# A change to a kernel

A Trainium2 kernel in Tile for eight cores. Each change is traced through the code before it is run; then its result is given, and at the end why.

## The inputs

From the reference program:

~~~python
kernel_name = 'mk_vit_tower_d1_tok_img256_4c2545'
~~~

The reference program's inputs, by name, type and shape, before any split over the cores:

~~~text
x: bfloat16 [16, 3, 512, 512]
L0_tok_W: bfloat16 [256, 768]
L0_tok_b: bfloat16 [256]
L0_attn_w_qkv: bfloat16 [256, 768]
L0_attn_w_out: bfloat16 [256, 256]
L0_attn_b_out: bfloat16 [256]
L0_attn_kan_a: bfloat16 [256]
L0_attn_kan_b: bfloat16 [256]
L0_ffn_sW1: bfloat16 [256, 256]
L0_ffn_sb1: bfloat16 [256]
L0_ffn_sW2: bfloat16 [256, 128]
L0_ffn_sb2: bfloat16 [128]
L0_ffn_sW3: bfloat16 [128, 256]
L0_ffn_sb3: bfloat16 [256]
L0_ffn_eW1: bfloat16 [4, 256, 128]
L0_ffn_eb1: bfloat16 [4, 128]
L0_ffn_eW2: bfloat16 [4, 128, 64]
L0_ffn_eb2: bfloat16 [4, 64]
L0_ffn_eW3: bfloat16 [4, 64, 256]
L0_ffn_eb3: bfloat16 [4, 256]
L0_ffn_gW: bfloat16 [256, 4]
L0_ffn_gb: bfloat16 [4]
~~~

## The kernel

This version passes the check below. Parts that the changes do not touch are left out, as marked.

~~~python
import itertools
from collections import deque
import numpy as np
# ... lines 4 to 13 stand in the diff
PSUM = bass.MemoryType.PSUM
NTOK = 1024
CW = 512
CSC = 65536.0 / (4.0 * np.pi)
WSC = 16.0
MR = 1.5 * 2.0**23 * 2048.0
SINSC = float(2.0 * np.pi / 65536.0 * (1.0 - 1e-6))
PSC = 32.0 ** -0.5
# ... lines 22 to 24 left out
def _consts():
    ru = np.zeros((128, 4, 2, 128), np.float32)
    rv = np.zeros((128, 4, 64), np.float32)
    for j in range(4):
# ... lines 29 to 39 left out
        for c in range(64):
            rv[64, j, c] = -1538.0 if (c % 8) < 4 else -1536.0
    rr = np.zeros((128, 2, 32), np.float32)
# ... lines 43 to 45 left out
    mask = np.zeros((128, 4, 8), np.float32)
    for p in range(128):
        mask[p, p // 32, :] = 1.0
    rep = np.zeros((16, 2, 128), np.float32)
    for i in range(16):
        for t in range(2):
            for g in range(4):
                rep[i, t, g * 32 + t * 16 + i] = 1.0
    ident = np.zeros((128, 2, 256), np.float32)
    for p in range(128):
        ident[p, 0, p] = 1.0
        ident[p, 1, 128 + p] = 1.0
# ... lines 58 to 64 stand in the diff
        if p >= 64:
            mag[0, 2, p] = 3074.0
    isl = np.zeros((128, 1), np.float32)
    for p in range(128):
        isl[p] = 1.0 if 32 <= p < 64 else 0.0
    tri = np.tile((np.arange(4)[None, :] < np.arange(4)[:, None]).astype(np.float32).reshape(1, 16), (128, 4))
# ... lines 71 to 77 stand in the diff
class K:
    def __init__(self, tc, ins, out, dev):
        self.tc, self.nc, self.ins, self.out, self.dev = tc, tc.nc, ins, out, dev
        self.lag = deque()
    def pa(self):
# ... lines 83 to 88 stand in the diff
                self.lag.popleft()()
    def setup(self):
        nc, ins, C = self.nc, self.ins, self.const
        cs = _consts()
        shapes = dict(ident=BF16, mag=F16, ru=F16, rv=F16, rr=BF16, mask=F32, rep=BF16, sel=BF16)
        self.t = t = {n: C.tile(list(cs[n].shape), d, name="c_" + n) for n, d in shapes.items()}
        def table(n, eng):
            eng.dma_start(out=t[n][:], in_=nc.inline_tensor(cs[n], name="tab_" + n)[:, :])
        with self.tc.sbuf_pool(name="wtmp", bufs=1) as W:
            wn = W.tile([128, 2, 768], BF16, name="wn")
            wq = W.tile([128, 2, 768], BF16, name="wq")
# ... lines 100 to 106 stand in the diff
            table("mag", nc.scalar)
            table("ru", nc.scalar)
            table("rv", nc.scalar)
            ab = W.tile([16, 2, 8, 2], BF16, name="ab")
            for n, k in enumerate(("L0_attn_kan_a", "L0_attn_kan_b")):
                nc.sync.dma_start(out=ab[:, n, :, :].rearrange("p q r -> p (q r)"),
# ... lines 113 to 119 stand in the diff
            self.ones256 = C.tile([128, 128], BF16, name="ones256")
            nc.vector.memset(self.ones256[:], 1.0 / 256.0)
            self.ones32 = C.tile([128, 32], BF16, name="ones32")
# ... lines 123 to 129 stand in the diff
            self.lncs = C.tile([128, 1], F32, name="lncs")
            nc.vector.memset(self.lncs[:], float(np.log(CSC / WSC)))
            self.wq = C.tile([128, 2, 256], F16, name="wq")
            self.wkd = C.tile([128, 2, 4, 2, 2, 32], F16, name="wkd")
            self.wk = C.tile([128, 2, 256], F16, name="wk")
            self.wv = C.tile([128, 2, 256], F16, name="wv")
            self.wks = C.tile([128, 2, 2, 4, 3, 4, 8], F16, name="wks")
            nc.vector.memset(self.wks[:], 0.0)
            warm = W.tile([128, 512], BF16, name="warm")
            nc.vector.memset(warm[:], 0.0)
# ... lines 140 to 146 stand in the diff
            idn = self.id3[:, 0, 0:128]
            for q in range(4):
                ps = self.pd()
                pb = ps[:].bitcast(BF16).rearrange("p (x t f) -> p x t f", x=4, t=2)
                for x in range(4):
# ... lines 152 to 159 stand in the diff
                        self.wkd[:, et, :, :, m, :].rearrange("p h j d -> p (h j) d"),
                        wq[:, et, 256:512].rearrange("p (h d) -> p h d", d=32), WSC)
                for tt in range(2):
                    for x in range(2):
                        nc.vector.tensor_scalar_mul(
                            self.wks[:, et, tt, :, x, :, :].rearrange("p s j r -> p j s r"),
                            wq[:, et, 256 + 128 * tt:256 + 128 * tt + 128].rearrange("p (j s r) -> p j s r", j=4, s=4), WSC)
                for tt in range(2):
                    nc.vector.tensor_scalar_mul(
                        self.wk[:, et, 128 * tt:128 * tt + 128].rearrange("p (s j r) -> p j s r", s=4, j=4),
                        wq[:, et, 256 + 128 * tt:256 + 128 * tt + 128].rearrange("p (j s r) -> p j s r", j=4, s=4), -WSC)
            for et in range(2):
                nc.vector.tensor_scalar_mul(self.wv[:, et, :], wq[:, et, 512:768], WSC)
                nc.vector.tensor_scalar_mul(self.wq[:, et, :], wq[:, et, 0:256], WSC)
            self.kan_weights(ab, W)
    def setup2(self):
        nc, ins, C = self.nc, self.ins, self.const
        todo = []
        def vec(name, pat, shape):
            b = C.tile(shape, BF16, name="b_" + name)
# ... lines 180 to 188 left out
        self.wo = wload("wo", ins["L0_attn_w_out"][:, :].rearrange("(t p) k -> p t k", p=128), [128, 2, 256])
# ... lines 190 to 195 left out
        self.sw1 = wload("sw1", ins["L0_ffn_sW1"][:, :].rearrange("(t p) k -> p t k", p=128), [128, 2, 256])
        self.sw2 = wload("sw2", ins["L0_ffn_sW2"][:, :].rearrange("(t p) k -> p t k", p=128), [128, 2, 128])
        self.sw3 = wload("sw3", ins["L0_ffn_sW3"][:, :], [128, 256])
        self.ew1 = C.tile([128, 4, 2, 128], BF16, name="ew1")
        self.ew2 = C.tile([128, 4, 64], BF16, name="ew2")
        self.ew3 = C.tile([128, 2, 256], BF16, name="ew3")
# ... lines 202 to 205 left out
        self.gw = wload("gw", ins["L0_ffn_gW"][:, :].rearrange("(t p) k -> p t k", p=128), [128, 2, 4])
        self.gb = wload("gb", ins["L0_ffn_gb"][:].rearrange("(o k) -> o k", o=1), [1, 4])
        self.b3 = C.tile([5, 256], BF16, name="b3")
# ... lines 209 to 212 left out
    def kan_weights(self, ab, W):
        nc, ins, C = self.nc, self.ins, self.const
        if True:
# ... lines 216 to 230 left out
            ps = self.pd()
            for tA in range(2):
                nc.tensor.matmul(ps[:, 0:16], lhsT=self.t["rep"][:, 128 * tA:128 * tA + 128],
                                 rhs=gc[:, tA, :, :, :].rearrange("p c b q -> p (c b q)"),
                                 start=(tA == 0), stop=(tA == 1))
            self.wT = C.tile([128, 2, 32], BF16, name="wT")
            mk = self.t["mask"][:, 0:32].rearrange("p (g v) -> p g v", g=4)
# ... lines 238 to 272 stand in the diff
        if not have:
            nc.gpsimd.tensor_copy(hb, h)
# ... lines 275 to 281 stand in the diff
            nc.vector.tensor_tensor(hc[:, et, 0:n], h[:, et, :], pm[:, 0:n], ALU.subtract)
            if fast:
                nc.scalar.activation(sq[:, et, 0:n], hc[:, et, 0:n], ACTF.Square)
            else:
                nc.vector.tensor_tensor(sq[:, et, 0:n], hc[:, et, 0:n], hc[:, et, 0:n], ALU.mult)
        for _ in range(3):
# ... lines 288 to 294 stand in the diff
        rs = lv
        if bias is None:
            nc.scalar.activation(rs[:, 0:n], lv[:, 0:n], ACTF.Exp, scale=-0.5)
        else:
            nc.scalar.activation(rs[:, 0:n], lv[:, 0:n], ACTF.Exp, scale=-0.5, bias=bias[:])
        yield
        self.lnout = hc, rs
    def ln1(self, b, c, fast, hb=None):
        nc, wk = self.nc, self.work
        sl = slice(CW * c, CW * c + CW)
        have = hb is not None
        if not have:
            hb = wk.tile([128, 2, CW], BF16, name="hb", bufs=2)
        yield from self.ln(self.h[b][:, :, sl], hb[:], CW, self.lncs, fast, have)
        hc, rs = self.lnout
        xn = wk.tile([128, 2, CW], F16, name="xn", bufs=2)
        for et in range(2):
            nc.vector.tensor_tensor(xn[:, et, :], hc[:, et, :], rs[:], ALU.mult)
        self.xn[b, c] = xn
        yield
    def kproj_direct(self, b, c):
        nc, wk = self.nc, self.work
        sl = slice(CW * c, CW * c + CW)
        xn = self.xn[b, c]
        ck = self.t["mag"][:, 256:352]
        for t in range(2):
# ... lines 321 to 328 stand in the diff
                nc.vector.scalar_tensor_tensor(self.ys[t][0:96, s, sl], y, self.isl[0:96, 0:1], hi[0:96, :], ALU.mult, ALU.subtract)
                yield
    def kproj(self, b, c, fast):
        nc, wk = self.nc, self.work
        sl = slice(CW * c, CW * c + CW)
        xn = self.xn[b, c]
        engs = [nc.sync, nc.gpsimd] if fast else [nc.sync]
        n = 0
# ... lines 337 to 344 stand in the diff
            nc.vector.tensor_scalar(hi[:], y, MR, MR, ALU.add, ALU.subtract)
            nc.vector.tensor_tensor(lo[:], hi[:], y, ALU.subtract)
            ys = self.ys[t]
            for s in range(4):
                for x, q in ((0, hi), (1, lo)):
                    engs[n % len(engs)].dma_start(out=ys[32 * x:32 * x + 32, s, sl], in_=q[32 * s:32 * s + 32, :])
                    n += 1
            yield
    def qv(self, b, c, fast):
        nc = self.nc
        sl = slice(CW * c, CW * c + CW)
        xn = self.xn[b, c]
# ... lines 357 to 363 stand in the diff
                for m in range(2):
                    r = 64 * (j % 2) + 32 * m
                    nc.sync.dma_start(out=self.qz[b][r:r + 32, 4 * t + j, sl], in_=qc[32 * j:32 * j + 32, :])
            yield
        for p2 in range(2):
            ps = self.pd()
# ... lines 370 to 377 stand in the diff
        nc = self.nc
        sl = slice(CW * c, CW * c + CW)
        xn = self.xn[b, c]
        for hp2 in range(2):
            pc = self.pa()
            for i in range(2):
# ... lines 384 to 391 stand in the diff
            yield
    def sin_tile(self, pp, name, bufs):
        o = self.uvp.tile([128, 2, CW], BF16, name=name, bufs=bufs)
        y = pp[:].bitcast(I16).rearrange("p (h n s) -> p h n s", h=2, s=2)[:, :, :, 0]
        self.nc.scalar.activation(o[:], y, ACTF.Sin, scale=SINSC)
        return o
    def kan(self, b):
        nc = self.nc
        ru = self.t["ru"][:].rearrange("p (j k f) -> p j k f", j=4, k=2)
        rv = self.t["rv"][:].rearrange("p (j f) -> p j f", j=4)
        rr = self.t["rr"][:].rearrange("p (s f) -> p s f", s=2)
        def T(P, st, g, jj, m):
            v, u = st["v"], st["u"]
            Tt = self.pd()
            for sp in range(2):
                for k in range(2):
                    q = 64 * sp + 32 * k
                    nc.tensor.matmul(Tt[q:q + 32, :], lhsT=self.wT[:, m, :], rhs=u[sp, k][:, jj, :],
                                     start=True, stop=True, tile_position=(0, q))
            z = self.zp.tile([128, CW], BF16, name="z")
# ... lines 412 to 424 left out
        for c in range(2):
            sl = slice(CW * c, CW * c + CW)
            for hp in range(4):
                t, j0 = hp // 2, 2 * (hp % 2)
                ys = self.ys[t]
                blk = {}
                for g in range(2):
# ... lines 432 to 452 left out
                    self.lag.append(lambda blk=blk, st=st, g=g, hp=hp, sl=sl: R(blk, st, g, hp, sl))
    def attn(self, b):
        nc = self.nc
        def AV(blk, p, kt, t):
            if kt == 0:
                blk["av"] = self.pd()
            av = blk["av"]
            for hl in range(2):
                for jj in range(2):
                    j = 2 * hl + jj
                    h = 4 * t + j
                    nc.tensor.matmul(av[32 * j:32 * j + 32, 0:256], lhsT=self.vt[b][:, kt, 32 * h:32 * h + 32], rhs=p[:, jj, hl, :],
                                     start=(kt == 0), stop=(kt == 7), tile_position=(0, 32 * j), skip_group_check=True)
            for hl in range(2):
                for jj in range(2):
                    j = 2 * hl + jj
                    nc.tensor.matmul(av[32 * j:32 * j + 32, 256:512], lhsT=self.ones32[:], rhs=p[:, jj, hl, :],
                                     start=False, stop=(kt == 7), tile_position=(0, 32 * j), skip_group_check=True)
            if kt == 7:
# ... lines 472 to 482 stand in the diff
                    for hl in range(2):
                        for jj in range(2):
                            for ct in range(4):
                                nc.tensor.matmul(S[32 * ct:32 * ct + 32, 512 * jj + 256 * hl:512 * jj + 256 * hl + 256],
                                                 lhsT=self.kT[b][:, 2 * t + hl, 128 * kt + 32 * ct:128 * kt + 32 * ct + 32],
                                                 rhs=self.qz[b][:, 2 * (2 * t + hl) + jj, qs],
                                                 start=(hl == 0), stop=True, tile_position=(0, 32 * ct), skip_group_check=True)
                    p = self.ptp.tile([128, 2, 2, 256], BF16, name="pt")
                    nc.scalar.activation(p[:].rearrange("p j h q -> p (j h q)"), S[:], ACTF.Exp, scale=PSC)
                    self.pump(2 if len(self.lag) > 1 else 1)
                    self.lag.append(lambda blk=blk, p=p, kt=kt, t=t: AV(blk, p, kt, t))
                    yield
    def ffn(self, b, off, N, fast=False):
        nc, wk = self.nc, self.work
        nt = N // 128
        sl = slice(off, off + N)
        h2 = wk.tile([128, 2, CW], F32, name="h2")
        hb2 = wk.tile([128, 2, CW], BF16, name="hb", bufs=2)
# ... lines 501 to 507 stand in the diff
        hc, rs = self.lnout
        xn = wk.tile([128, 2, CW], BF16, name="xn2")
        for et in range(2):
            nc.vector.tensor_tensor(xn[:, et, 0:N], hc[:, et, 0:N], rs[:, 0:N], ALU.mult)
        yield
        yield
        pg = self.pd()
# ... lines 515 to 521 stand in the diff
        def small(name, shape, d=F32):
            return wk.tile(shape, d, name=name)
        def bc(a):
            return a[:].rearrange("p (n o) -> p n o", o=1).to_broadcast([128, nt, 4])
        mx = small("mx", [128, nt])
        V.tensor_reduce(mx[:], g3, AX.X, ALU.max)
        ex = small("ex", [128, nt, 4])
        V.tensor_tensor(ex[:], g3, bc(mx), ALU.subtract)
        yield
        nc.scalar.activation(ex[:], ex[:], ACTF.Exp)
        sm = small("sm", [128, nt])
        V.tensor_reduce(sm[:], ex[:], AX.X, ALU.add)
        V.reciprocal(sm[:], sm[:])
        pr = small("pr", [128, nt, 4])
        V.tensor_tensor(pr[:], ex[:], bc(sm), ALU.mult)
        cnt = small("cnt", [128, nt, 4])
        gt = small("gt", [128, 4 * nt, 4])
        eq = small("eq", [128, 4 * nt, 4])
        for n in range(nt):
# ... lines 541 to 544 left out
        tri = self.t["mask"][:, 33:97].rearrange("p (n e) -> p n e", e=4)[:, 0:4 * nt, :]
        V.tensor_tensor(eq[:], eq[:], tri, ALU.mult)
        V.tensor_tensor(gt[:], gt[:], eq[:], ALU.add)
        V.tensor_reduce(cnt[:].rearrange("p n e -> p (n e)"), gt[:], AX.X, ALU.add)
        V.tensor_scalar(cnt[:], cnt[:], 1.5, None, ALU.is_lt)
        V.tensor_reduce(mx[:], pr[:], AX.X, ALU.max)
        V.tensor_tensor(pr[:], pr[:], bc(mx), ALU.subtract)
        yield
        yield
        nc.scalar.activation(pr[:], pr[:], ACTF.Exp)
        yield "PRE"
        V.tensor_tensor(pr[:], pr[:], cnt[:], ALU.mult)
        V.tensor_reduce(sm[:], pr[:], AX.X, ALU.add)
        V.reciprocal(sm[:], sm[:])
        wt = small("wtt", [128, nt, 5], BF16)
        nc.gpsimd.memset(wt[:], 1.0)
        V.tensor_tensor(wt[:, :, 0:4], pr[:], bc(sm), ALU.mult)
        yield
        pt = self.pd()
        ptb = pt[:].bitcast(BF16)
# ... lines 565 to 584 stand in the diff
            else:
                V.tensor_scalar(e1[:, 0:N], pe1[:, 0:N], self.eb1[:, e:e + 1], 0.0, ALU.add, ALU.max)
            e1s.append(e1)
            yield
# ... lines 589 to 595 stand in the diff
        for r in range(2):
# ... lines 597 to 603 stand in the diff
            nc.tensor.matmul(pw[:, 0:N], lhsT=self.t["sel"][:, 128 * r:128 * r + 128], rhs=wT[:, 0:N], start=True, stop=True)
            V.tensor_tensor(g2[:, r, 0:N], pw[:, 0:N], e2[:, 0:N], ALU.mult)
            yield
        yield
# ... lines 608 to 622 stand in the diff
                nc.scalar.copy(dst, ps[:].rearrange("p (i f) -> p i f", i=2))
            else:
                V.tensor_copy(dst, ps[:].rearrange("p (i f) -> p i f", i=2))
            yield
    def exp_table(self):
        self.nc.scalar.preload_act_table_set("natural_log_exp_and_others")
    def drive(self, main, fillers, rate):
        acc, n = 0.0, 0
        pending = list(fillers)
        for _ in main:
            n += 1
            acc += rate
            while acc >= 1.0:
                acc -= 1.0
                for f in pending:
                    if f[0] <= n:
                        try:
                            next(f[1])
                        except StopIteration:
                            pending.remove(f)
                        break
# ... lines 644 to 649 stand in the diff
            if x == mark:
                return
    def flush(self):
        while self.lag:
            self.pump()
    def run(self):
# ... lines 656 to 658 left out
        with (P("const", 1) as self.const, P("pers", 1) as pers, P("big", 2) as self.big,
              Q("psa", 2) as self.psa, Q("psd", 4) as self.psd):
            self.xt, self.xn = {}, {}
            t8 = lambda n: pers.tile([128, 4, NTOK], BF16, name=n)
            self.h = [pers.tile([128, 2, NTOK], F32, name=f"h{b}") for b in range(2)]
            self.vt = [pers.tile([128, 8, 256], BF16, name=f"vt{b}") for b in range(2)]
# ... lines 665 to 670 stand in the diff
                  tc.manual_schedule(engines={mybir.EngineType.PE, mybir.EngineType.Activation})):
                run = lambda *gs: [None for g in gs for _ in g]
                ch = itertools.chain
                self.exp_table()
# ... lines 675 to 722 stand in the diff
    body(tc, ins, outs[0])
~~~

## The check

Each version is built for the chip and then run in the instruction-level simulator with its race detector on. The run must end, and the outputs must be finite and agree with the reference within bounds. A version can fail by a data race, a semaphore race, a deadlock, NaN or inf, wrong values, a read of memory that it has not written, or a refusal by the build. The simulator fills memory that was never written with NaN and refuses most reads of bytes that still belong to an earlier tile. Tile gives a tile its slot at its first write; tiles of one tag take their slots in the order in which the code first writes them, while other ready work may be reordered; a deadlock over slots is found when the kernel is built.

## Change 1, to the kernel above

~~~diff
--- before.py
+++ after.py
@@ -4,10 +4,12 @@
 import ml_dtypes
 import concourse.tile as tile
 from concourse import bass, mybir
+from concourse.kernels.custom_comms.mesh import tile_mesh_allgather_device
 F32 = mybir.dt.float32
 BF16 = mybir.dt.bfloat16
 F16 = mybir.dt.float16
 I16 = mybir.dt.int16
+I32 = mybir.dt.int32
 ACTF = mybir.ActivationFunctionType
 ALU = mybir.AluOpType
 AX = mybir.AxisListType
@@ -58,7 +60,8 @@
     sel = np.zeros((5, 2, 128), np.float32)
     for e in range(4):
         sel[e, e // 2, (e % 2) * 64:(e % 2) * 64 + 64] = 1.0
-    mag = np.full((1, 3, 128), 3072.0, np.float32)
+    mag = np.zeros((128, 3, 128), np.float32)
+    mag[0] = 3072.0
     for p in range(128):
         if (p // 32) % 2 == 0:
             mag[0, 1, p] = 3076.0
@@ -71,7 +74,7 @@
     mask = np.concatenate([mask.reshape(128, 32), isl, tri], axis=1)
     h = np.float16
     bf = ml_dtypes.bfloat16
-    return dict(ident=ident.reshape(128, 512).astype(bf), mag=mag.reshape(1, 384).astype(h),
+    return dict(ident=ident.reshape(128, 512).astype(bf), mag=mag.reshape(128, 384).astype(h),
                 ru=ru.reshape(128, 1024).astype(h), rv=rv.reshape(128, 256).astype(h), rr=rr.reshape(128, 64).astype(bf),
                 mask=mask.astype(np.float32), rep=rep.reshape(16, 256).astype(bf),
                 sel=sel.reshape(5, 256).astype(bf))
@@ -83,6 +86,11 @@
         return self.psa.tile([128, 1024], F32, name="pa")
     def pd(self):
         return self.psd.tile([128, 512], F32, name="pd")
+    def mm(self, out, lhsT, rhs, start, stop):
+        for ct in range(lhsT.shape[-1] // 32):
+            c = slice(32 * ct, 32 * ct + 32)
+            self.nc.tensor.matmul(out[c], lhsT=lhsT[:, c], rhs=rhs, start=start, stop=stop,
+                                  tile_position=(0, 32 * ct), skip_group_check=True)
     def pump(self, n=1):
         for _ in range(n):
             if self.lag:
@@ -100,7 +108,7 @@
             tokb = W.tile([128, 2], BF16, name="tokb")
             table("ident", nc.sync)
             nc.scalar.dma_start(out=wn[:], in_=ins["L0_tok_W"][:, :].rearrange("(t p) k -> p t k", p=128))
-            self.load_x(0)
+            self.load_x(0, 0, [nc.sync, nc.scalar])
             with nc.allow_non_contiguous_dma("small bias vectors"):
                 nc.scalar.dma_start(out=tokb[:], in_=ins["L0_tok_b"][:].rearrange("(t p) -> p t", p=128))
             nc.sync.dma_start(out=wq[:], in_=ins["L0_attn_w_qkv"][:, :].rearrange("(t p) k -> p t k", p=128))
@@ -113,7 +121,7 @@
                                   in_=ins[k][:].rearrange("(i w) -> i w", i=16))
             for n in ("rep", "mask", "rr"):
                 table(n, nc.sync)
-            self.load_x(1)
+            self.load_x(0, 1, [nc.sync])
             for q in range(2):
                 nc.gpsimd.memset(self.ys[q][64:96, :, CW:], -8192.0)
             self.id3 = t["ident"][:].rearrange("p (t f) -> p t f", t=2)
@@ -123,7 +131,7 @@
             nc.vector.memset(self.ones32[:], 1.0)
             self.onesr = C.tile([1, 128], BF16, name="onesr")
             nc.vector.memset(self.onesr[:], 1.0)
-            self.row4096 = C.tile([1, 512], F16, name="row4096")
+            self.row4096 = C.tile([128, 512], F16, name="row4096")
             nc.vector.memset(self.row4096[:], 4096.0)
             self.epst = C.tile([128, 1], F32, name="epst")
             nc.vector.memset(self.epst[:], EPS)
@@ -140,7 +148,7 @@
             ps = self.pd()
             for _ in range(9):
                 nc.tensor.matmul(ps[:], lhsT=self.ones256[:], rhs=warm[:], start=True, stop=True)
-            self.wt = C.tile([128, 16, 2, 128], BF16, name="wt")
+            self.wt = C.tile([128, 8, 2, 128], BF16, name="wt")
             nc.vector.memset(self.wt[:, :, :, :].rearrange("p x t f -> p (x t f)")[32:64, :], 0.0)
             self.tokb = C.tile([128, 2], F32, name="f_tokb")
             nc.vector.tensor_copy(self.tokb[:], tokb[:])
@@ -152,8 +160,9 @@
                     for et in range(2):
                         src = wn[:, et, :].rearrange("p (r x) -> p x r", x=16)[:, 4 * q + x, :]
                         nc.tensor.transpose(pb[0:48, x, et, :], src, idn)
-                nc.vector.tensor_copy(self.wt[0:48, 4 * q:4 * q + 4, :, :], pb[0:48, :, :, :])
-                nc.scalar.copy(self.wt[64:112, 4 * q:4 * q + 4, :, :], pb[0:48, :, :, :])
+                p4 = pb.rearrange("p (i o) t f -> p i o t f", o=2)
+                nc.vector.tensor_copy(self.wt[0:48, 2 * q:2 * q + 2, :, :], p4[0:48, :, 0, :, :])
+                nc.scalar.copy(self.wt[64:112, 2 * q:2 * q + 2, :, :], p4[0:48, :, 1, :, :])
             for et in range(2):
                 for m in range(2):
                     nc.vector.tensor_scalar_mul(
@@ -238,35 +247,31 @@
             for m in range(2):
                 src = ps[:, 8 * m:8 * m + 8].rearrange("p (o v) -> p o v", o=1).to_broadcast([128, 4, 8])
                 nc.vector.tensor_tensor(self.wT[:, m, :].rearrange("p (g v) -> p g v", g=4), mk, src, ALU.mult)
-    def load_x(self, b):
-        nc = self.nc
+    def load_x(self, b, c, engs):
         xt = self.big.tile([128, 16, 512], BF16, name="big")
         x = self.ins["x"]
-        for half in range(2):
-            for c in range(3):
-                src = x[b, c, 256 * half:256 * half + 256, :].rearrange("(n y) w -> y n w", y=16)
-                eng = nc.scalar if (half == 1 and b == 0) else nc.sync
-                eng.dma_start(out=xt[64 * half + 16 * c:64 * half + 16 * c + 16, :, :], in_=src)
-        self.xt[b] = xt
-    def embed(self, b, hb=None):
+        n = 0
+        for ch in range(3):
+            src = x[b, ch, 256 * c:256 * c + 256, :].rearrange("(n y) w -> y n w", y=16)
+            for r, w in ((16 * ch, 0), (64 + 16 * ch, 1)):
+                engs[n % len(engs)].dma_start(out=xt[r:r + 16, :, 0:512 - w], in_=src[:, :, w:])
+                n += 1
+            if ch == 0:
+                engs[-1].dma_start(out=xt[48:64, :, :], in_=src)
+        self.xt[b, c] = xt
+    def embed(self, b, c, hb=None):
         nc = self.nc
-        xt = self.xt[b]
+        xt = self.xt[b, c]
+        sl = slice(CW * c, CW * c + CW)
         for et in range(2):
-            ps = [self.pd(), self.pd()]
-            for px in range(16):
-                for half in range(2):
-                    r = slice(64 * half, 64 * half + 48)
-                    nc.tensor.matmul(ps[half][:].rearrange("p (n w) -> p n w", n=16),
-                                     lhsT=self.wt[r, px, et, :],
-                                     rhs=xt[r, :, :].rearrange("p n (w x) -> p n w x", x=16)[:, :, :, px],
-                                     start=(px == 0), stop=(px == 15))
-                if px % 4 == 3:
-                    yield
-            for half in range(2):
-                sl = slice(CW * half, CW * half + CW)
-                nc.vector.tensor_scalar_add(self.h[b][:, et, sl], ps[half][:], self.tokb[:, et:et + 1])
-                if hb is not None:
-                    nc.scalar.activation(hb[half][:, et, :], ps[half][:], ACTF.Identity, bias=self.tokb[:, et:et + 1])
+            ps = self.pd()
+            for i in range(8):
+                self.mm(ps[:].rearrange("p (n w) -> p n w", n=16), self.wt[0:112, i, et, :],
+                        xt[0:112, :, :].rearrange("p n (w x) -> p n w x", x=16)[:, :, :, 2 * i], i == 0, i == 7)
+                yield
+            if hb is not None:
+                nc.scalar.activation(hb[:, et, :], ps[:], ACTF.Identity, bias=self.tokb[:, et:et + 1])
+            nc.vector.tensor_scalar_add(self.h[b][:, et, sl], ps[:], self.tokb[:, et:et + 1])
         yield
     def ln(self, h, hb, n, bias, fast, have=False):
         nc, wk = self.nc, self.work
@@ -275,7 +280,7 @@
             yield
         pm = self.pd()
         for et in range(2):
-            nc.tensor.matmul(pm[:, 0:n], lhsT=self.ones256[:], rhs=hb[:, et, :], start=(et == 0), stop=(et == 1))
+            self.mm(pm[:, 0:n], self.ones256[:], hb[:, et, :], et == 0, et == 1)
         hc = wk.tile([128, 2, CW], F32, name="hc")
         sq = wk.tile([128, 2, CW], BF16, name="sq")
         for et in range(2):
@@ -288,7 +293,7 @@
             yield
         pv = self.pd()
         for et in range(2):
-            nc.tensor.matmul(pv[:, 0:n], lhsT=self.ones256[:], rhs=sq[:, et, 0:n], start=(et == 0), stop=(et == 1))
+            self.mm(pv[:, 0:n], self.ones256[:], sq[:, et, 0:n], et == 0, et == 1)
         yield
         lv = wk.tile([128, CW], F32, name="lv")
         nc.scalar.activation(lv[:, 0:n], pv[:, 0:n], ACTF.Ln, bias=self.epst[:])
@@ -321,8 +326,9 @@
             for s in range(4):
                 ps = self.pd()
                 for et in range(2):
-                    nc.tensor.matmul(ps[0:96, :], lhsT=self.wks[:, et, t, s, :, :, :].rearrange("p x j r -> p (x j r)"), rhs=xn[:, et, :], start=(et == 0), stop=False)
-                nc.tensor.matmul(ps[0:96, :], lhsT=ck, rhs=self.row4096[:], start=False, stop=True)
+                    self.mm(ps[0:96, :], self.wks[:, et, t, s, :, :, :].rearrange("p x j r -> p (x j r)"), xn[:, et, :], et == 0, False)
+                    yield
+                self.mm(ps[0:96, :], ck, self.row4096[:], False, True)
                 y = ps[0:96, :].bitcast(I16).rearrange("p (n s) -> p n s", s=2)[:, :, 0]
                 hi = wk.tile([128, CW], F16, name="hi", bufs=2)
                 nc.vector.tensor_scalar(hi[0:96, :], y, MR, MR, ALU.add, ALU.subtract)
@@ -337,8 +343,9 @@
         for t in range(2):
             ps = self.pd()
             for et in range(2):
-                nc.tensor.matmul(ps[:], lhsT=self.wk[:, et, 128 * t:128 * t + 128], rhs=xn[:, et, :], start=(et == 0), stop=False)
-            nc.tensor.matmul(ps[:], lhsT=self.t["mag"][:, 0:128], rhs=self.row4096[:], start=False, stop=True)
+                self.mm(ps[:], self.wk[:, et, 128 * t:128 * t + 128], xn[:, et, :], et == 0, False)
+                yield
+            self.mm(ps[:], self.t["mag"][:, 0:128], self.row4096[:], False, True)
             y = ps[:].bitcast(I16).rearrange("p (n s) -> p n s", s=2)[:, :, 0]
             hi = wk.tile([128, CW], F16, name="hi", bufs=2)
             lo = wk.tile([128, CW], F16, name="lo", bufs=2)
@@ -357,7 +364,8 @@
         for t in range(2):
             ps = self.pd()
             for et in range(2):
-                nc.tensor.matmul(ps[:], lhsT=self.wq[:, et, 128 * t:128 * t + 128], rhs=xn[:, et, :], start=(et == 0), stop=(et == 1))
+                self.mm(ps[:], self.wq[:, et, 128 * t:128 * t + 128], xn[:, et, :], et == 0, et == 1)
+                yield
             qc = self.work.tile([128, CW], BF16, name="qc", bufs=2)
             nc.vector.tensor_scalar_mul(qc[:], ps[:], 1.0 / CSC)
             for j in range(4):
@@ -370,8 +378,8 @@
             for i in range(2):
                 kt = 2 * p2 + i
                 for et in range(2):
-                    nc.tensor.matmul(ps[:, 256 * i:256 * i + 256], lhsT=xn[:, et, 128 * kt:128 * kt + 128],
-                                     rhs=self.wv[:, et, :], start=(et == 0), stop=(et == 1))
+                    self.mm(ps[:, 256 * i:256 * i + 256], xn[:, et, 128 * kt:128 * kt + 128], self.wv[:, et, :], i == 0 and et == 0, et == 1)
+                yield
             nc.vector.tensor_scalar_mul(self.vt[b][:, 4 * c + 2 * p2:4 * c + 2 * p2 + 2, :], ps[:].rearrange("p (i f) -> p i f", i=2), 1.0 / CSC)
             yield
     def mc(self, b, c):
@@ -384,8 +392,8 @@
                 hp = 2 * hp2 + i
                 o = pc[:, CW * i:CW * i + CW]
                 for et in range(2):
-                    nc.tensor.matmul(o, lhsT=self.wkd[:, et, hp, :, :, :].rearrange("p j m d -> p (j m d)"), rhs=xn[:, et, :], start=(et == 0), stop=False)
-                nc.tensor.matmul(o, lhsT=self.t["mag"][:, 128:256], rhs=self.row4096[:], start=False, stop=True)
+                    self.mm(o, self.wkd[:, et, hp, :, :, :].rearrange("p j m d -> p (j m d)"), xn[:, et, :], et == 0, False)
+                self.mm(o, self.t["mag"][:, 128:256], self.row4096[:], False, True)
             y = pc[:].bitcast(I16).rearrange("p (h n s) -> p h n s", h=2, s=2)[:, :, :, 0]
             nc.scalar.activation(self.kT[b][:, 2 * hp2:2 * hp2 + 2, sl], y, ACTF.Sin, scale=SINSC)
             self.pump()
@@ -472,11 +480,13 @@
                 rc = self.work.tile([128, 256], F32, name="rc")
                 nc.vector.reciprocal(rc[:], av[:, 256:512])
                 nc.vector.tensor_tensor(self.oT[b][:, t, blk["qs"]], av[:, 0:256], rc[:], ALU.mult)
+                nc.vector.tensor_reduce(self.fl[b][:, blk["n"]:blk["n"] + 1], rc[:], AX.X, ALU.max)
+                nc.vector.tensor_reduce(self.fl[b][:, 8 + blk["n"]:9 + blk["n"]], av[:, 256:512], AX.X, ALU.max)
         self.exp_table()
         for qc in range(4):
             qs = slice(256 * qc, 256 * qc + 256)
             for t in range(2):
-                blk = {"qs": qs}
+                blk = {"qs": qs, "n": 2 * qc + t}
                 for kt in range(8):
                     ks = slice(128 * kt, 128 * kt + 128)
                     S = self.pa()
@@ -501,7 +511,8 @@
         for et in range(2):
             ps = self.pd()
             for t in range(2):
-                nc.tensor.matmul(ps[:, 0:N], lhsT=self.wo[:, t, 128 * et:128 * et + 128], rhs=self.oT[b][:, t, sl], start=(t == 0), stop=(t == 1))
+                self.mm(ps[:, 0:N], self.wo[:, t, 128 * et:128 * et + 128], self.oT[b][:, t, sl], t == 0, t == 1)
+                yield
             nc.vector.scalar_tensor_tensor(h2[:, et, 0:N], ps[:, 0:N], self.bout[:, et:et + 1], self.h[b][:, et, sl], ALU.add, ALU.add)
         yield
         yield from self.ln(h2[:, :, 0:N], hb2[:, :, 0:N], N, None, fast)
@@ -515,7 +526,7 @@
         g3 = pg[:, 0:4 * nt].rearrange("p (n e) -> p n e", n=nt)
         for n in range(nt):
             for et in range(2):
-                nc.tensor.matmul(g3[:, n, :], lhsT=xn[:, et, 128 * n:128 * n + 128], rhs=self.gw[:, et, :], start=(et == 0), stop=False)
+                nc.tensor.matmul(g3[:, n, :], lhsT=xn[:, et, n:N:nt], rhs=self.gw[:, et, :], start=(et == 0), stop=False)
             nc.tensor.matmul(g3[:, n, :], lhsT=self.onesr[:], rhs=self.gb[:], start=False, stop=True)
         yield
         V = nc.vector
@@ -565,20 +576,20 @@
         for n in range(nt):
             nc.tensor.transpose(ptb[0:5, 128 * n:128 * n + 128], wt[:, n, :], self.id3[:, 0, 0:128])
         wT = small("wTt", [5, CW], BF16)
-        V.tensor_copy(wT[:, 0:N], ptb[0:5, 0:N])
+        V.tensor_copy(wT[:, 0:N].rearrange("e (p n) -> e n p", n=nt), ptb[0:5, 0:N].rearrange("e (n p) -> e n p", n=nt))
         yield
         s1 = wk.tile([128, 2, CW], BF16, name="s1")
         for q in range(2):
             ps = self.pd()
             for et in range(2):
-                nc.tensor.matmul(ps[:, 0:N], lhsT=self.sw1[:, et, 128 * q:128 * q + 128], rhs=xn[:, et, 0:N], start=(et == 0), stop=(et == 1))
+                self.mm(ps[:, 0:N], self.sw1[:, et, 128 * q:128 * q + 128], xn[:, et, 0:N], et == 0, et == 1)
             V.tensor_scalar(s1[:, q, 0:N], ps[:, 0:N], self.sb1[:, q:q + 1], 0.0, ALU.add, ALU.max)
             yield
         e1s = []
         for e in range(4):
             pe1 = self.pd()
             for et in range(2):
-                nc.tensor.matmul(pe1[:, 0:N], lhsT=self.ew1[:, e, et, :], rhs=xn[:, et, 0:N], start=(et == 0), stop=(et == 1))
+                self.mm(pe1[:, 0:N], self.ew1[:, e, et, :], xn[:, et, 0:N], et == 0, et == 1)
             e1 = wk.tile([128, CW], BF16, name="e1", bufs=4)
             if fast:
                 nc.scalar.activation(e1[:, 0:N], pe1[:, 0:N], ACTF.Relu, bias=self.eb1[:, e:e + 1])
@@ -589,7 +600,7 @@
         s2 = wk.tile([128, CW], BF16, name="s2")
         ps = self.pd()
         for q in range(2):
-            nc.tensor.matmul(ps[:, 0:N], lhsT=self.sw2[:, q, :], rhs=s1[:, q, 0:N], start=(q == 0), stop=(q == 1))
+            self.mm(ps[:, 0:N], self.sw2[:, q, :], s1[:, q, 0:N], q == 0, q == 1)
         V.tensor_scalar(s2[:, 0:N], ps[:, 0:N], self.sb2[:, 0:1], 0.0, ALU.add, ALU.max)
         yield
         g2 = wk.tile([128, 2, CW], BF16, name="g2")
@@ -597,7 +608,9 @@
             pe2 = self.pd()
             for q in range(2):
                 e = 2 * r + q
-                nc.tensor.matmul(pe2[64 * q:64 * q + 64, 0:N], lhsT=self.ew2[:, e, :], rhs=e1s[e][:, 0:N], start=True, stop=True, tile_position=(0, 64 * q))
+                for k in range(2):
+                    nc.tensor.matmul(pe2[64 * q + 32 * k:64 * q + 32 * k + 32, 0:N], lhsT=self.ew2[:, e, 32 * k:32 * k + 32], rhs=e1s[e][:, 0:N],
+                                     start=True, stop=True, tile_position=(0, 64 * q + 32 * k))
             e2 = wk.tile([128, CW], BF16, name="e2")
             V.tensor_scalar(e2[:, 0:N], pe2[:, 0:N], self.eb2[:, r:r + 1], 0.0, ALU.add, ALU.max)
             pw = self.pd()
@@ -608,15 +621,16 @@
         for n2 in range(nt // 2):
             ps = self.pd()
             for i in range(2):
-                n = 2 * n2 + i
-                ts_ = slice(128 * n, 128 * n + 128)
+                ts_ = slice(2 * n2 + i, N, nt)
                 o = ps[:, 256 * i:256 * i + 256]
-                nc.tensor.matmul(o, lhsT=s2[:, ts_], rhs=self.sw3[:], start=True, stop=False)
+                self.mm(o, s2[:, ts_], self.sw3[:], i == 0, False)
                 for r in range(2):
-                    nc.tensor.matmul(o, lhsT=g2[:, r, ts_], rhs=self.ew3[:, r, :], start=False, stop=False)
+                    self.mm(o, g2[:, r, ts_], self.ew3[:, r, :], False, False)
+                yield
                 for et in range(2):
-                    nc.tensor.matmul(o[:, 128 * et:128 * et + 128], lhsT=hb2[:, et, ts_], rhs=self.id3[:, 0, 0:128], start=False, stop=False)
-                nc.tensor.matmul(o, lhsT=wT[:, ts_], rhs=self.b3[:], start=False, stop=True)
+                    self.mm(o[:, 128 * et:128 * et + 128], hb2[:, et, ts_], self.id3[:, 0, 0:128], False, False)
+                nc.tensor.matmul(o, lhsT=wT[:, ts_], rhs=self.b3[:], start=False, stop=True, skip_group_check=True)
+                yield
             r0 = off // 128 + 2 * n2
             dst = self.res[b][:, r0:r0 + 2, :]
             if fast:
@@ -644,6 +658,56 @@
         for f in pending:
             for _ in f[1]:
                 pass
+    def flag(self, b):
+        nc, wk = self.nc, self.work
+        mx = wk.tile([128, 1], F32, name="flm")
+        nc.vector.tensor_reduce(mx[:], self.fl[b][:], AX.X, ALU.max)
+        bad = wk.tile([128, 1], BF16, name="flb")
+        nc.vector.tensor_scalar(bad[:], mx[:], 1e18, None, ALU.is_gt)
+        yield
+        ps = self.pd()
+        nc.tensor.matmul(ps[0:32, 0:1], lhsT=self.ones32[:], rhs=bad[:], start=True, stop=True, tile_position=(0, 0))
+        cnt = wk.tile([1, 1], I32, name="flc")
+        nc.vector.tensor_copy(cnt[:], ps[0:1, 0:1])
+        self.cnt = cnt
+        yield
+    def guard(self, b, chunks):
+        rv = self.nc.values_load(self.cnt[0:1, 0:1], min_val=0, max_val=128)
+        with self.tc.If(rv > 0):
+            self.attn_max(b)
+            for off, N in chunks:
+                for _ in self.ffn(b, off, N):
+                    pass
+    def attn_max(self, b):
+        nc, wk = self.nc, self.work
+        for h in range(8):
+            for qt in range(8):
+                qs = slice(128 * qt, 128 * qt + 128)
+                S = self.pa()
+                for k in range(2):
+                    nc.tensor.matmul(S[:, 512 * k:512 * k + 512], lhsT=self.qz[b][:, h, qs], rhs=self.kT[b][:, h // 2, 512 * k:512 * k + 512], start=True, stop=True)
+                mx = wk.tile([128, 1], F32, name="fmx")
+                nc.vector.tensor_reduce(mx[:], S[:], AX.X, ALU.max)
+                nc.vector.tensor_scalar_mul(mx[:], mx[:], -PSC)
+                p = self.ptp.tile([128, 2, 2, 256], BF16, name="pt")
+                pf = p[:].rearrange("p j h q -> p (j h q)")
+                sm = wk.tile([128, 1], F32, name="fsm")
+                nc.scalar.activation(pf, S[:], ACTF.Exp, scale=PSC, bias=mx[:], accum_out=sm[:])
+                nc.vector.reciprocal(sm[:], sm[:])
+                nc.vector.tensor_scalar_mul(pf, pf, sm[:, 0:1])
+                tp = self.pd()
+                tb = tp[:].bitcast(BF16)
+                for kt in range(8):
+                    nc.tensor.transpose(tb[:, 128 * kt:128 * kt + 128], pf[:, 128 * kt:128 * kt + 128], self.id3[:, 0, 0:128])
+                pT = self.ptp.tile([128, 2, 2, 256], BF16, name="pt")
+                pTf = pT[:].rearrange("p j h q -> p (j h q)")
+                nc.vector.tensor_copy(pTf, tb)
+                o = self.pd()
+                r = slice(32 * (h % 4), 32 * (h % 4) + 32)
+                for kt in range(8):
+                    nc.tensor.matmul(o[r, 0:128], lhsT=self.vt[b][:, kt, 32 * h:32 * h + 32], rhs=pTf[:, 128 * kt:128 * kt + 128],
+                                     start=(kt == 0), stop=(kt == 7), tile_position=(0, r.start))
+                nc.vector.tensor_copy(self.oT[b][r, h // 4, qs], o[r, 0:128])
     def until(self, gen, mark):
         for x in gen:
             yield
@@ -665,6 +729,7 @@
             self.ys = [pers.tile([128, 4, NTOK], F16, name=f"ys{t}") for t in range(2)]
             self.setup()
             self.isl = self.t["mask"][:, 32:33]
+            self.fl = [pers.tile([128, 16], F32, name=f"fl{b}") for b in range(2)]
             self.kT = [t8("kT0"), t8("kT1")]
             self.qz = [pers.tile([128, 8, NTOK], BF16, name="qz0"), None]
             with (P("work", 1) as self.work, P("uvp", 1) as self.uvp, P("zp", 5) as self.zp, P("ptp", 3) as self.ptp,
@@ -675,48 +740,64 @@
                 self.setup2()
                 nc.gpsimd.memset(self.qz[0][:], 0.0)
                 hb0 = [self.work.tile([128, 2, CW], BF16, name="hb", bufs=2) for _ in range(2)]
-                run(self.embed(0, hb0))
+                run(self.embed(0, 0, hb0[0]))
+                self.load_x(1, 0, [nc.sync])
+                a = self.ln1(0, 0, True, hb0[0])
+                for _ in range(4):
+                    next(a)
+                run(self.embed(0, 1, hb0[1]))
+                self.load_x(1, 1, [nc.sync])
+                run(a)
+                kp = self.kproj_direct(0, 0)
+                for _ in range(6):
+                    next(kp)
+                run(self.ln1(0, 1, True, hb0[1]))
+                self.drive(ch(self.mc(0, 0), self.kan(0)),
+                           [(1, kp), (1, self.kproj(0, 1, True)), (6, self.mc(0, 1)), (6, self.embed(1, 0)), (6, self.embed(1, 1)), (6, self.qv(0, 0, False)), (6, self.qv(0, 1, False))], 1.1)
                 qk = self.big.tile([128, 16, 512], BF16, name="big")
                 self.qz[1] = qk[:].rearrange("p (h i) n -> p h (i n)", i=2)
                 nc.gpsimd.memset(self.qz[1], 0.0)
-                run(self.ln1(0, 0, True, hb0[0]))
-                kp = self.kproj_direct(0, 0)
-                next(kp)
-                next(kp)
-                run(self.ln1(0, 1, True, hb0[1]))
-                self.drive(ch(self.mc(0, 0), self.kan(0)),
-                           [(1, kp), (1, self.kproj(0, 1, True)), (6, self.mc(0, 1)), (6, self.qv(0, 0, False)), (6, self.qv(0, 1, False)), (6, self.embed(1))], 0.8)
                 orr = self.big.tile([128, 16, 512], BF16, name="big")
                 orr = orr[:].rearrange("p (i h) (n) -> p i (h n)", i=4)
                 self.oT = [orr[:, i, :].rearrange("p (t n) -> p t n", t=2) for i in range(2)]
                 self.res = [orr[:, 2 + i, :].rearrange("p (n f) -> p n f", n=8) for i in range(2)]
                 f00 = self.ffn(0, 0, 512)
                 self.drive(self.attn(0),
-                           [(1, ch(self.ln1(1, 0, False), self.kproj(1, 0, False), self.qv(1, 0, False),
-                                   self.ln1(1, 1, False), self.kproj(1, 1, False), self.qv(1, 1, False))),
-                            (36, self.until(f00, "PRE"))], 0.8)
-                self.drive(ch(self.mc(1, 0), self.mc(1, 1), self.kan(1)), [(4, f00)], 0.5)
-                self.drive(self.attn(1), [(3, self.ffn(0, 512, 512)), (35, self.ffn(1, 0, 512)), (51, self.ffn(1, 512, 256))], 1.0)
+                           [(1, ch(self.ln1(1, 0, False), self.kproj(1, 0, False), self.ln1(1, 1, False), self.kproj(1, 1, False),
+                                   self.qv(1, 0, False), self.qv(1, 1, False))),
+                            (36, self.until(f00, "PRE"))], 1.1)
+                self.drive(ch(self.mc(1, 0), self.mc(1, 1), self.kan(1)), [(4, f00), (50, self.flag(0))], 0.5)
+                at = self.attn(1)
+                self.drive(itertools.islice(at, 32), [(3, self.ffn(0, 512, 512))], 1.5)
                 self.flush()
+                self.guard(0, [(0, 512), (512, 512)])
+                self.send(0, 0, 512)
+                self.send(0, 512, 512)
+                self.drive(at, [(2, self.ffn(1, 0, 512)), (18, self.ffn(1, 512, 256))], 1.5)
+                self.flush()
+                run(self.flag(1))
+                self.guard(1, [(0, 512), (512, 256)])
+                self.send(1, 0, 512)
+                self.send(1, 512, 256)
                 run(self.ffn(1, 768, 256, True))
-            if self.dev:
-                for b in range(2):
-                    nc.sync.dma_start(out=self.out[b, :, :].rearrange("(n p) e -> p n e", p=128), in_=self.res[b])
-            else:
-                self.gather(pers)
-    def gather(self, pers):
+                self.send(1, 768, 256)
+    def act(self, f):
+        f()
+        yield
+    def send(self, b, off, N):
         tc, nc = self.tc, self.nc
+        nt = N // 128
+        src = self.res[b][:, off // 128:off // 128 + nt, :].rearrange("p n e -> p (n e)")
+        if self.dev:
+            nc.sync.dma_start(out=self.out[b, off:off + N, :].rearrange("(p n) e -> p (n e)", n=nt), in_=src)
+            return
         grp = [list(range(8))]
-        for b in range(2):
-            every = nc.dram_tensor(f"every{b}", [8, 128, 8 * 256], BF16)
-            mine = nc.dram_tensor(f"mine{b}", [128, 8 * 256], BF16)
-            nc.sync.dma_start(out=mine[:, :], in_=self.res[b].rearrange("p n e -> p (n e)"))
-            from concourse.kernels.custom_comms.mesh import tile_mesh_allgather_device
-            tile_mesh_allgather_device(tc, every[:, :, :], mine[:, :], replica_groups=grp)
-            for r in range(8):
-                eng = nc.sync if r % 2 == 0 else nc.scalar
-                eng.dma_start(out=self.out[2 * r + b, :, :].rearrange("(n p) e -> p n e", p=128),
-                              in_=every[r, :, :].rearrange("p (n e) -> p n e", n=8))
+        every = nc.dram_tensor(f"every{b}_{off}", [8, 128, nt * 256], BF16)
+        mine = nc.dram_tensor(f"mine{b}_{off}", [128, nt * 256], BF16)
+        nc.sync.dma_start(out=mine[:, :], in_=src)
+        tile_mesh_allgather_device(tc, every[:, :, :], mine[:, :], replica_groups=grp)
+        dst = self.out[:, :, :].rearrange("(r b) t e -> b r t e", b=2)[b, :, off:off + N, :]
+        nc.sync.dma_start(out=dst.rearrange("r (p n) e -> r p (n e)", n=nt), in_=every[:, :, :])
 def body(tc, ins, out, dev=False):
     K(tc, ins, out, dev).run()
 def kernel(tc, ins, outs):
~~~

### Trace

1. The diff, in order.
   - Imports and `I32`. `mag` becomes [128, 384] with only row 0 non-zero, and `row4096` becomes [128, 512].
   - `mm` splits a matmul into 32-column tiles at PSUM partitions 32ct.
   - `load_x`/`embed` now work per (b, c). `wt` is [128, 8, 2, 128], and even and odd pixels are stacked on K = 112.
   - `ln`, `kproj*`, `qv`, `mc` and `ffn` use `mm`, with extra yields.
   - `attn` writes `fl[b]` columns n and 8+n.
   - `ffn` takes tokens with step nt, and `wT` is permuted to match.
   - New: `flag`, `guard` (`tc.If`), `attn_max`, and `send` in place of `gather`. The drive schedule is new, and `attn(1)` is cut at 32.

2. `embed` weights. In `rearrange("p (i o) t f -> p i o t f", o=2)`, x = 2i+o. For q=0, x=0 goes to `wt[0:48, 0]` and x=1 to `wt[64:112, 0]`. For q=3, x=3 goes to `wt[64:112, 7]`, pixel 15. So slot i holds pixels 2i and 2i+1. Rows 48:64 stay zero from the memset of [32:64].

3. Does `embed` read unwritten `xt` bytes?
   - Rows 0:48 are filled in full.
   - Rows 48:64 get the `ch == 0` filler, so zero weights meet finite data.
   - Rows 64:112 get columns 0:511 from `src[:, :, 1:]`, and column 511 is never written.
   - The read is `[:, :, :, 2 * i]`, whose last column is 16·31+14 = 510. Rows 112:128 are not named.
   - Column 2i of the shifted rows is pixel 2i+1, which matches step 2. No unwritten byte is read.

4. `big` slots (two). The order is x00, x01, x10, x11, qk, orr.
   - x10 is first written after `run(self.embed(0, 0, ...))`, and x11 after `embed(0, 1)`.
   - qk's memset follows the first `drive`, whose tail drains all fillers, so `embed(1, 0)` and `embed(1, 1)` are already issued.
   - orr is first written in `attn(0)`. Every wait points backwards, so no cycle forms.

5. `mm` and written-bits.
   - The Trainium skill (PSUM) says a first matmul clears bits over the whole bank for the quadrants it writes.
   - Each `mm` tile writes one quadrant, and all used quadrants get their own start.
   - `qv`: i=0, et=0 starts. At i=1 the start is False, but columns 256:512 have clear bits and are overwritten. et=1 then adds.
   - The `ffn` output has the same shape: `i == 0` starts, and i=1 begins on cleared bits.
   - `ps[0:96]` uses three tiles and only 0:96 is read. Each `pe2` quadrant starts itself.

6. Row tiles. That page warns about two row tiles in one bank. `mm` always uses row 0, and `mag`/`row4096` are padded to K=128, so those accumulate from the same row tile as the projections. The K=5 `b3` matmul also starts at row 0, overlapping the others rather than sitting in a separate row tile. The padded rows of `mag` are zero, so the sum is still 4096 times row 0. No conflict between separate row tiles is visible.

7. Token permutation, N=512, nt=4.
   - Gate column n takes tokens `n:N:4`, so partition p is token 4p+n.
   - The transpose puts it at 128n+p, and `"e (p n) -> e n p"` copies it back to 4p+n.
   - Output i takes `slice(2*n2+i, N, 4)`. The last case starts at 3 and ends at 511, which is 128 columns.
   - `send` writes `"(p n) e -> p (n e)"`, the same token. The 256 case has nt=2 and works alike.
   - `dst` index 2r+b equals the old `2 * r + b`, and the five output ranges are disjoint.

8. Does `kan(0)` read `ys` before `kproj_direct` writes it in code order?
   - Each s now takes three steps, and six `next(kp)` finish s=0,1 of t=0.
   - At rate 1.1, after main yield n about 1.1n steps are done. s=2,3 need six steps, so n=6; all 18 need n=17. `kproj(0, 1)` follows by about n=24.
   - `mc(0, 0)` gives two yields. The inner yields of `kan` are left out.
   - If a g block reads s=2g and 2g+1, four yields per block suffice for the second block. The 50-yield trigger of `flag(0)` and the four `u[sp, k]` sine tiles suggest more than three. This is not settled by a printed line and stays a risk.

9. Open PSUM tiles across new yields, `psd` having four.
   - `embed` holds one bank for eight yields, where the old code held two for four.
   - `qv`, `kproj` and the `ffn` output each hold one. One filler advances at a time because of `break`.
   - `attn` adds one `av`; `kan` adds `Tt` and its R tile.
   - Slots come from a free pool: the old `av` already outlived many filler tiles. Three or so long-held tiles leave room.
   - The paused `a` holds at most `pm` or `pv` while `embed(0, 1)` uses one at a time.

10. The `attn(1)` cut. Eight blocks of eight yields give 64. `islice(at, 32)` ends exactly after block 3, and `flush` emits its last AV, so no `av` is open at the `If`. `ffn(1, 0, 512)` then has `oT` 0:512. At resumed yield 17 the pump emits the last AV of block 5, so trigger 18 for `ffn(1, 512, 256)` is late enough.

11. `flag`. `n = 2*qc+t` runs 0 to 7, so all 16 columns of `fl` are written. The last AV of `attn(0)` is pumped by `mc(1, 0)`, well before n=50; `flag(1)` follows a flush. `bad` is 0 or 1 and the count is at most 128, inside `max_val`. `cnt` is copied to int32 in SBUF by VectorE, which may read PSUM.

12. `guard`. Its branch reads `qz`, `kT`, `vt` and `h` of that b, all still live: `qz[0]` is persistent and qk keeps its slot. Its operands fit: `S` halves are one bank each, `tb` is 1024 bf16 in one bank, and `o[r]` uses its own quadrant. With sane inputs the count is zero and the branch is skipped. Whether `values_load` accepts this call under a manual schedule is a builder matter that no printed line contradicts.

13. `send`. DRAM names `every{b}_{off}` are unique, all cores call five gathers in the same order, and none is inside the `If`. The helper's semaphores are not printed; the passing code already called it twice in one kernel.

14. Space. `wt` shrinks by 8·2·128·2 = 4096 bytes per partition. `fl` and the new small tiles add a few hundred at most.

15. Weighing. No certain fault emerged. The riskiest new access is the unfilled column 511 of the shifted rows, closed by `[:, :, :, 2 * i]` stopping at 510. The remaining doubts are the hidden yields in `kan` and the collectives now issued mid-kernel. The forecast is a pass.

Verdict before the run: it passes the check (chance of passing: 73 in 100).

### Result

The version passed the check.

## Why change 1 passed

A near version deadlocked:

~~~text
concourse.bass_interp.DeadlockException: Deadlock detected!
Tile pt_7592 (needed by I-7585, BassTileConditionalBlock from kernel.py::676) is waiting for a slot of tag 'pt' (without tag= or offset=, a tile's tag is its name) of pool 'ptp' (bufs=3); only 1 of that tag's slots is held (by pt_7560), but this control-flow block can't start until as many are free as its body uses.
If the tiles on a line above must be live at the same time, raise bufs= for their tag or give some of them another tag.
Core 0, ins I-10219, InstMatmult from kernel.py::496 deadlocked waiting for instruction I-7585, BassTileConditionalBlock from kernel.py::676 to start in instruction I-10219
[cut]
~~~

From that version to this one:

~~~diff
--- before.py
+++ after.py
@@ -768,7 +768,11 @@
                             (36, self.until(f00, "PRE"))], 1.1)
                 self.drive(ch(self.mc(1, 0), self.mc(1, 1), self.kan(1)), [(4, f00), (50, self.flag(0))], 0.5)
-                f01 = ch(self.ffn(0, 512, 512), self.act(lambda: self.guard(0, [(0, 512), (512, 512)])),
-                         self.act(lambda: self.send(0, 0, 512)), self.act(lambda: self.send(0, 512, 512)))
-                self.drive(self.attn(1), [(3, f01), (35, self.ffn(1, 0, 512)), (51, self.ffn(1, 512, 256))], 1.4)
+                at = self.attn(1)
+                self.drive(itertools.islice(at, 32), [(3, self.ffn(0, 512, 512))], 1.5)
+                self.flush()
+                self.guard(0, [(0, 512), (512, 512)])
+                self.send(0, 0, 512)
+                self.send(0, 512, 512)
+                self.drive(at, [(2, self.ffn(1, 0, 512)), (18, self.ffn(1, 512, 256))], 1.5)
                 self.flush()
                 run(self.flag(1))
~~~

The place that could most easily break is `guard`, whose `tc.If` body uses `pa`, `pd` and `pt` tiles. By the near version's message, such a block "can't start until as many are free as its body uses". That is the deciding rule, and it comes from the message. `attn_max` writes two `pt` tiles per pass, pass after pass, from a pool of three; with one slot held and two free the block still could not start, so it wants all three. And `attn` keeps `p` alive in `self.lag` until its AV is pumped.

In the near version `guard(0, ...)` ran through `act` as a filler in the middle of `attn(1)`. An AV lambda was then still queued, since each `yield` of `attn` follows a `self.lag.append`, so a `pt` slot was held by a tile whose reader comes later in the code. The message says the tile `pt_7592`, needed by the block, waits while `pt_7560` holds one slot, and a PE matmul waits for the block to start. Counted from the hunk headers, line 496 is the score matmul into `S` in `attn`, not an AV. PE is under `manual_schedule`, so that matmul stays in code order behind the block, and the held tile's AV, which is pumped after it, stays behind both.

Here `itertools.islice(at, 32)` stops after four whole blocks (4 × 8 yields), the drive drains `ffn(0, 512, 512)`, and `self.flush()` emits every queued AV before `self.guard(0, ...)`. All readers of `pt` and `av` then precede the block. `guard(1, ...)` likewise follows a `flush` and `run(self.flag(1))`.

On a chip. No chip run of this version is shown, and a pass in the simulator leaves that open.

The trace in hindsight. The forecast was right. Step 10 decided it: 32 yields are four whole blocks and the flush emits the last AV, "so no `av` is open at the `If`". It named `av`; the near version's message names `pt`, which the same flush releases. Step 12 checked the branch's operands but did not count its `pt` slots, and step 15 named the shifted column 511 as riskiest, not the `If`.

No step that the verdict rests on was false. Step 11 holds: the `self.pump()` ahead of the first yield of `mc(1, 0)` emits the last AV of `attn(0)`, well before n=50. Step 1 is loose in one place: the diff adds no yields to `ln` or `mc`.

Step 8 rested on left-out lines of `kan`, and step 13 on the unprinted helper. The pass settles both doubts in the simulator, and `values_load` too.

To carry over. When a conditional block that allocates pool tiles is put into interleaved code under `manual_schedule`, check that every deferred reader of tiles of the same tags is emitted before the block, or that those tags have slots to spare, since the block needs as many slots free as its body uses before it can start.
